# A change to a kernel

A Trainium2 kernel in raw Bass. Each change is traced through the code before it is run; then its result is given, and at the end why.

## The inputs

The reference program's inputs, by name, type and shape:

~~~text
x: float32 [16, 64, 256]
ctx_1024: float32 [16, 1601, 256]
mask_BxS2_bk0: bool [16, 1601]
L0_xattn_g1: float32 [256]
L0_xattn_b1: float32 [256]
L0_xattn_g2: float32 [256]
L0_xattn_b2: float32 [256]
L0_xattn_Wq: float32 [256, 1024]
L0_xattn_Wkv: float32 [256, 2048]
L0_xattn_Wout: float32 [1024, 256]
L0_attn_W_q: float32 [256, 256]
L0_attn_b_q: float32 [256]
L0_attn_W_k: float32 [256, 256]
L0_attn_b_k: float32 [256]
L0_attn_W_v: float32 [256, 256]
L0_attn_b_v: float32 [256]
L0_attn_W_o: float32 [256, 256]
L0_attn_b_o: float32 [256]
L0_ffn_w1: float32 [4, 256, 1024]
L0_ffn_b1: float32 [4, 1024]
L0_ffn_w2: float32 [4, 1024, 256]
L0_ffn_b2: float32 [4, 256]
L0_ffn_wr: float32 [256, 4]
L0_ffn_br: float32 [4]
~~~

## The kernel

This version passes the check below. Parts that the changes do not touch are left out, as marked.

~~~python
from contextlib import ExitStack
import numpy as np
import concourse.bass as bass
from concourse import mybir
ALU = mybir.AluOpType
ACT = mybir.ActivationFunctionType
AX = mybir.AxisListType
F32 = mybir.dt.float32
F32R = mybir.dt.float32r
BF16 = mybir.dt.bfloat16
U8 = mybir.dt.uint8
P = 128
B, L, D = 16, 64, 256
N = 1601
KD = D // P
HX, DX = 16, 64
PAIRS = HX // 2
INNER = HX * DX
E4, HID = 4, 1024
HT = HID // P
ROWS = B * L
RT = ROWS // P
# ... lines 23 to 31 left out
STAT = [*range(1, CH + 1), 0]
QK_RING = 4
WCOLS = {"wout": (0, PAIRS, D), "wqk": (2048, KD, 2 * D), "wvs": (3072, KD, D), "wos": (3584, KD, D)}
# ... lines 35 to 46 stand in the diff
X_AT = {"W": 6, "P3": 10, "N0": 3, "N1": 7, "S4": 6, "S0": 10, "S1": 12}
Y_AT = {"P7": 9, "N2": 0, "N3": 0, "S2": 3, "S3": 3, "H": (3, 3, 5, 6, 8, 9, 10)}
H_CHUNKS = ((13, 0, 1), (2, 3), (4, 5), (6, 7), (8, 9), (10, 11), (12,))
# ... lines 50 to 132 left out
def load_o(sp, to, o_scratch, n, arrived):
    rt, h = n // 2, n % 2
    sp.dma_start(to.rearrange("p b k q n -> p b (k q n)").bitcast(F32),
                 o_scratch[h, :, 2 * rt:2 * rt + 2, :]).then_inc(arrived, 16)
# ... lines 137 to 142 left out
    def __init__(self, off, turn=None):
        self.off, self.turn = off, turn
# ... lines 145 to 157 left out
def wait(eng, sem, batch, k, c):
    assert batch.turn is None or batch.least(k, c) > 0
    if batch.least(k, c) > 0:
        eng.wait_ge(sem, batch.lin(k, c))
# ... lines 162 to 177 left out
def split_pair(pe, out, weights, moving, first, last):
    for n, (a, b) in enumerate(HL3):
        mm = pe.matmul(out, weights(a), moving(b), start=first and n == 0, stop=last and n == 2)
    return mm
class Link:
    def __init__(self, eng, sem, n, each, before):
        self.eng, self.sem, self.n, self.each, self.k = eng, sem, n, each, before
# ... lines 185 to 188 left out
class Context:
    def __init__(self, nc, ins, lat_scratch, qk_scratch, W, ctx):
        def sb(name, shape, dt):
            return ctx.enter_context(nc.sbuf_tensor(name, shape, dt))
        def sem(name):
            return ctx.enter_context(nc.semaphore(name))
        self.W, self.rows, self.mask = W, ins["ctx"], ins["mask"]
# ... lines 196 to 221 left out
    def load_rows(self, sp, n, index, g):
# ... lines 223 to 228 left out
        else:
            sp.dma_start(self.raw[L:P, 12, :], self.rows[index, TAIL:LAST, :]).then_inc(self.rows_in[3], 16)
            sp.dma_start(self.raw[0:L, 12, :], self.lat_scratch[index]).then_inc(self.rows_in[3], 16)
    def load_centre(self, sp, n, index):
        wait(sp, self.keys_done, n, 4, 0)
        wait(sp, self.k_full, n, 8, 0)
        sp.dma_start(self.raw[:, 13, :], self.rows[index, LAST, :].partition_broadcast(P)).then_inc(self.rows_in[4], 16)
# ... lines 236 to 246 left out
    def load_q(self, sp, index):
        sp.dma_start(self.qk32[:, :, :, :, :].rearrange("p a k h l -> p (a k h) l"),
                     self.qk_scratch[:, :, index, :]).then_inc(self.q_in, 16)
    def mask_bias(self, pool, n):
        bias, mask8 = self.W["bias"], self.mask8
# ... lines 252 to 279 left out
        link(eng.tensor_tensor(self.xn0[:, :], self.xn0[:, :], self.W["b1"][:, :], ALU.add))
    def centre(self, eng, n, g):
# ... lines 282 to 294 left out
        eng.tensor_tensor(raw[0:L, 12, :], raw[0:L, 12, :], self.xn0[0:L, :], ALU.subtract).then_inc(self.keys_done, 1)
# ... lines 296 to 303 left out
def block_0(nc, ins, F, W, used, ctx):
    def sb(name, shape, dt):
        return ctx.enter_context(nc.sbuf_tensor(name, shape, dt))
    def sem(name):
        used.append(nc.alloc_semaphore(name))
        return used[-1]
# ... lines 310 to 314 left out
    b2 = sb("b2", [P, D], F32)
# ... lines 316 to 362 left out
    def _(sp):
        sp.dma_start(x[:, :, :], ins["x"].rearrange("(t p) d -> p t d", p=P)).then_inc(x_in, 16)
        sp.dma_start(g2[:, :], ins["g2"].partition_broadcast(P)).then_inc(g2_in, 16)
        sp.dma_start(b2[:, :], ins["b2x"].partition_broadcast(P)).then_inc(g2_in, 16)
# ... lines 367 to 372 left out
        sp.dma_start(W["b1"][:, :], ins["b1x"].partition_broadcast(P)).then_inc(g1_in, 16)
# ... lines 374 to 377 left out
        sp.dma_start(raw_of[2], ins["wv"].rearrange("(k p) n -> p k n", p=P)).then_inc(w_in[2], 16)
# ... lines 379 to 416 left out
        pool.tensor_tensor(W["wv"][:, :, 1, :], raw_of[2], W["wv"][:, :, 0, :].bitcast(F32), ALU.subtract).then_inc(wv_low, 1)
# ... lines 418 to 465 left out
    def _(act):
        def high_weight(n):
            act.wait_ge(w_in[n], 16)
            act.activation(split_of[n][:, :, 0, :], raw_of[n], ACT.Copy).then_inc(wh_done, 1)
        high_weight(0)
        for n in range(4):
            k, half = n % 2, n // 2
            act.wait_ge(lat_full, n + 1)
            act.activation(latT[k][:, 0, half * 512:half * 512 + 512], qk_bank[n][:, :], ACT.Copy).then_inc(lat_high, 1)
# ... lines 475 to 481 left out
        def absorb(m):
# ... lines 483 to 485 left out
            act.activation(qk_stage[m % QK_RING][:, 0, :], qk_bank[2 * (m % 3)][:, :], ACT.Copy).then_inc(qk_even, 1)
# ... lines 487 to 530 left out
def block_1(nc, ins, F, o_scratch, w_scratch, shared, used, ctx):
    W = shared
    def sb(name, shape, dt):
        return ctx.enter_context(nc.sbuf_tensor(name, shape, dt))
    def ps(name):
        return ctx.enter_context(nc.psum_tensor(name, [P, 512], F32))
    def sem(name):
        return ctx.enter_context(nc.semaphore(name))
# ... lines 539 to 577 left out
    def _(sp):
        def load_q_mask(n, index):
# ... lines 580 to 585 left out
            sp.dma_start(F.mask8[:, :], F.mask[index, :].partition_broadcast(P)).then_inc(mask_in, 16)
# ... lines 587 to 590 left out
        def load_w(n, index):
            wait(sp, w_low, n, 1, 0)
            sp.dma_start(w_raw[:, :], ins["wall"][:, index, :]).then_inc(w_raw_in, 16)
        def store_w(n, index):
            wait(sp, w_low, n, 1, 1)
            sp.dma_start(w_scratch[:, :, index, :].rearrange("q p c -> p q c"), w_split[:, :, :].bitcast(F32)).then_inc(w_out, 16)
# ... lines 597 to 644 left out
    def _(act):
        def half(b, events):
            for e in events:
# ... lines 648 to 651 left out
                if kind == "W":
                    wait(act, w_raw_in, b, 16, 16)
                    wait(act, w_out, b, 16, 0)
                    act.activation(w_split[:, 0, :], w_raw[:, :], ACT.Copy).then_inc(w_high, 1)
                if kind == "T":
# ... lines 657 to 659 left out
                    act.activation(probT[:, slot, 0, :], bank[:, :], ACT.Copy).then_inc(t_high, 1)
                if kind == "Q":
# ... lines 662 to 664 left out
                    act.activation(qkT[:, i % 2, :, 0, :], qk32[:, i, :, :, :].rearrange("p k h l -> p k (h l)"),
                                   ACT.Copy).then_inc(q_high, 1)
                if kind == "K":
# ... lines 668 to 672 left out
                    if g == 3:
                        wait(act, x0_done, b, 1, 0)
                        act.activation(x0next[:, k:k + 1], bank[:, at + P:at + P + 1], ACT.Copy).then_inc(x0_next, 1)
                    act.activation(keyT[:, k, 0, a * P:z * P], bank[:, at:at + (z - a) * P], ACT.Copy).then_inc(k_high, 1)
# ... lines 677 to 681 left out
                if kind == "O":
# ... lines 683 to 686 left out
                    for k in range(KD):
                        act.activation(outT[:, k, 0, :], o_bank[k][:, :], ACT.Identity, bias=x0T[:, k:k + 1]).then_inc(out_high, 1)
                if kind == "N":
# ... lines 690 to 696 left out
                    act.activation(val[:, a:z, 0, :], raw[:, a:z, :], ACT.Copy).then_inc(val_high, 1)
# ... lines 698 to 701 left out
    def _(dve):
        def half(b, events):
            for e in events:
# ... lines 705 to 708 left out
                if kind == "T":
                    slot, _ = value_bank(min(e[1], 1), e[2])
                    dve.tensor_tensor(probT[:, slot, 1, :], bank[:, :], probT[:, slot, 0, :].bitcast(F32),
                                      ALU.subtract).then_inc(t_done, 1)
                if kind == "Q":
                    i = e[1]
                    wait(dve, q_high, b, 8, i + 1)
                    dve.tensor_tensor(qkT[:, i % 2, :, 1, :], qk32[:, i, :, :, :].rearrange("p k h l -> p k (h l)"),
                                      qkT[:, i % 2, :, 0, :].bitcast(F32), ALU.subtract).then_inc(q_done, 1)
                if kind == "K":
# ... lines 719 to 722 left out
                    dve.tensor_tensor(keyT[:, k, 1, a * P:z * P], bank[:, at:at + (z - a) * P],
                                      keyT[:, k, 0, a * P:z * P].bitcast(F32), ALU.subtract).then_inc(k_done, 1)
# ... lines 725 to 728 left out
                        dve.tensor_copy(maxes[:, :, 4:5], W["bias"][:, KEYS:KEYS + 1].unsqueeze(1).to_broadcast([P, PAIRS, 1]))
                    if j == 0:
                        dve.tensor_copy(prob[:, i, KEYS:KEYS + 1], W["bias"][:, KEYS:KEYS + 1])
                    wait(dve, score_full, b, 32, 4 * i + j + 1)
                    s = slice(j * QTR, (j + 1) * QTR)
                    apart(dve.tensor_tensor_reduce(out=prob[:, i, s], in0=s_bank[j][:, 0:QTR], in1=W["bias"][:, s],
                                                   scale=1.0, scalar=NEG, op0=ALU.add, op1=ALU.max,
                                                   accum_out=maxes[:, i, j:j + 1]), mask_done).then_inc(score_out, 1)
# ... lines 737 to 768 left out
    def _(pe):
        ident = W["ident"]
        def half(b, events):
            for e in events:
# ... lines 773 to 814 left out
                if kind == "V":
                    h, c = e[1:]
                    slot, _ = value_bank(h, c)
                    if h == 1 and c < 2:
                        pe.wait_ge(t_done, Batch(b.off - 1, b.turn).use(("T", 2, c)) + 1)
# ... lines 820 to 823 left out
                    for k in range(KD):
                        if c == 0:
                            wait(pe, out_done[1 - h], b, 2, k - 1)
                        mm = split_pair(pe, o_bank[k][:, :], lambda q: val[:, c, q, k * P:(k + 1) * P],
                                        lambda q: probT[:, slot, q, :], c == 0, c == CH - 1)
                    mm.then_inc(pv_done, 1)
        periods(pe, lambda b, x, y: (half(b, x), half(b, y)))
def constants(nc, ctx):
    def sb(name, shape, dt):
# ... lines 833 to 838 stand in the diff
            "lat0": late[:, 4096:6144].rearrange("p (q n) -> p q n", q=2),
            "wq": late[:, 0:4096].rearrange("p (k q n) -> p k q n", k=KD, q=2),
            "wk": late_y[:, 0:4096].rearrange("p (a q n) -> p a q n", a=PAIRS, q=2),
            "wqk": late[:, 4096:6144].rearrange("p (k q n) -> p k q n", k=KD, q=2),
# ... lines 843 to 849 stand in the diff
            "headmask": sb("headmask", [P, HM], F32),
            "o_in": [ctx.enter_context(nc.semaphore(f"o2_in{n}")) for n in range(ORING)],
            "c_in": ctx.enter_context(nc.semaphore("c2_in")),
            "x_in": ctx.enter_context(nc.semaphore("x2_in")),
            "o_out": [ctx.enter_context(nc.semaphore(f"o_out{h}")) for h in range(2)],
            "w_out": ctx.enter_context(nc.semaphore("w_out")),
            "self_in": [ctx.enter_context(nc.semaphore(f"self_in{n}")) for n in range(4)],
            "w1_in": ctx.enter_context(nc.semaphore("w1_in")),
# ... lines 858 to 863 stand in the diff
    def sb(name, shape, dt):
        return ctx.enter_context(nc.sbuf_tensor(name, shape, dt))
    return {
        "g1": sb("g1", [P, D], F32),
# ... lines 868 to 874 stand in the diff
        return ctx.enter_context(nc.semaphore(name))
    H, DH = 16, D // 16
    x1 = x2
# ... lines 878 to 880 left out
    wv = sb("wv_self", [P, KD, 2, D], F32R)
# ... lines 882 to 895 left out
    attT = [sb("attT", [P, KD, 2, P], F32R), W["attT"]]
    xn2 = sb("xn2", [P, 2, D], F32)
    st = sb("st2", [P, 2, 2, 6], F32)
# ... lines 899 to 905 stand in the diff
    bqk, bv, bo, rot, causal, vmask, headmask = (W[n] for n in ("bqk", "bv", "bo", "rot", "causal", "vmask", "headmask"))
    w_in, c_in, x_in, o_in = W["self_in"], W["c_in"], W["x_in"], W["o_in"]
# ... lines 908 to 923 stand in the diff
        return (1, 7)[piece % 2] if t < TWO_BANKS else 1
    def heads_of(ap):
# ... lines 926 to 935 left out
    block = ctx.enter_context(nc.Block())
    @block.sync
    def _(sp):
        load_o(sp, units[1], o_scratch, 1, o_in[1])
        load_split(sp, wv, w_scratch, WCOLS["wvs"][0], w_in[2])
        load_o(sp, units[2], o_scratch, 2, o_in[2])
        load_split(sp, wo, w_scratch, WCOLS["wos"][0], w_in[3])
        for n in range(ORING, 2 * RT):
            if n == 2 * RT - 2:
                for h in range(2):
                    sp.wait_ge(W["o_out"][h], 16 * B)
            sp.wait_ge(S["y_full"], 2 * (n - ORING) + 2)
            load_o(sp, units[n % ORING], o_scratch, n, o_in[n % ORING])
            if n == 9:
                sp.dma_start(E["wrraw"][:, :, :], ins["wr"].rearrange("(k p) n -> p k n", p=P)).then_inc(W["r_in"], 16)
                sp.dma_start(E["br"][:, :], ins["br"].partition_broadcast(P)).then_inc(W["b_in"], 16)
                sp.dma_start(E["b1"][:, :, :], ins["b1"].rearrange("e p t -> p e t")).then_inc(W["b_in"], 16)
                sp.dma_start(E["b2"][:, :, :].rearrange("p e d -> p (e d)"), ins["b2e"].partition_broadcast(P)
                             ).then_inc(W["b_in"], 16)
        sp.wait_ge(S["y_full"], 2 * (2 * RT - 2))
        load_split(sp, E["w1"], w_scratch, W1_AT[0], W["w1_in"])
        sp.wait_ge(S["y_full"], 2 * (2 * RT - 1))
        load_split(sp, E["w2"], w_scratch, W2_AT[0], W["w2_in"])
    @block.scalar
    def _(act):
        def run(name, t):
# ... lines 962 to 978 left out
            if name == "b2":
                act.wait_ge(S["r_full"], t + 1)
# ... lines 981 to 983 left out
                act.activation(qT[:, z, :, :], rows[:, 0:2, :], ACT.Copy).then_inc(S["qT_done"], 1)
# ... lines 985 to 987 left out
            if name == "c1m":
                act.wait_ge(S["s_max"], t + 1)
                act.activation(sc[:, z, :, :], sc[:, z, :, :], ACT.Exp, scale=DH ** -0.5).then_inc(S["s_exp"], 1)
            if name == "c2":
                for r in range(2):
# ... lines 993 to 995 left out
                    act.activation(pt[:, z, 4 * r:4 * r + 4, :], bank[(6, 4)[r]][:, :].rearrange("p (a x) -> p a x", a=4),
                                   ACT.Copy).then_inc(S["p_out"], 1)
            if name == "d1":
                act.wait_ge(S["attT_full"], t + 1)
                if t >= 2:
# ... lines 1001 to 1006 stand in the diff
                               ACT.Copy).then_inc(S["xn2T_high"], 1)
        stages(run)
    @block.gpsimd
    def _(pool):
        link = Chain(pool, own["pool"])
# ... lines 1012 to 1016 left out
        def run(name, t):
            z = t % 2
            if name == "a1":
                moments(0, z, t, "a_stat", "a_rstd")
            if (name, t) == ("b1", 0):
                pool.wait_ge(c_in, 16 * 7)
                pool.tensor_tensor(bv[:, :], bv[:, :], vmask[:, :], ALU.mult).then_inc(pool_mask, 1)
                pool.wait_ge(pool_mask, 1)
            if name == "b1":
                pool.wait_ge(S["qk_biased"], t + 1)
                if t >= 2:
                    pool.wait_ge(S["r_full"], t - 1)
                cos, sin = (rot[:, n, :].unsqueeze(1).to_broadcast([P, 64, 8]) for n in range(2))
                src = qk[:, z, :].rearrange("p (a i) -> p a i", i=8)
                link(pool.tensor_tensor(rc[:, z, :].rearrange("p (a i) -> p a i", i=8), src, cos, ALU.mult))
                link(pool.tensor_tensor(rs[:, z, :].rearrange("p (a i) -> p a i", i=8), src, sin, ALU.mult))
                c, s, r = (m[:, z, :].rearrange("p (h two i) -> p h two i", two=2, i=8) for m in (rc, rs, rqk))
                pool.tensor_tensor(r[:, :, 0, :], c[:, :, 0, :], s[:, :, 1, :], ALU.subtract).then_inc(S["rot_done"], 1)
                pool.tensor_tensor(r[:, :, 1, :], s[:, :, 0, :], c[:, :, 1, :], ALU.add).then_inc(S["rot_done"], 1)
                pool.wait_ge(S["v_masked"], t + 1)
                pool.tensor_tensor(vblk[:, z, :, :], vblk[:, z, :, :], bv[:, :].unsqueeze(1).to_broadcast([P, 2, D]), ALU.add
                                   ).then_inc(S["v_done"], 1)
                pool.wait_ge(S["xn_done"], t + 1)
                pool.tensor_tensor(x1[:, t, :], x1[:, t, :], bo[:, :], ALU.add).then_inc(S["x1b_done"], 1)
            if name == "d2":
                moments(1, z, t, "d_stat", "d_rstd")
        stages(run)
    @block.vector
    def _(dve):
# ... lines 1046 to 1048 left out
        def low(to, src, high, done):
            dve.tensor_tensor(to, src, high.bitcast(F32), ALU.subtract).then_inc(S[done], 1)
        def run(name, t):
            z = t % 2
            if name[0] == "y":
                piece = int(name[1])
                dve.wait_ge(S["y_high"], 4 * t + piece + 1)
                for u in range(2):
                    rows = slice(u * L, u * L + L)
                    high, rest = (ysplit[rows, q, 2 * piece:2 * piece + 2, :, :].rearrange("p a b l -> p (a b) l") for q in range(2))
                    last = dve.tensor_tensor(rest, heads_of(bank[y_bank(t, piece)])[rows, :, u, :], high.bitcast(F32), ALU.subtract)
                last.then_inc(S["y_low"], 1)
# ... lines 1061 to 1093 left out
            if name == "c1m":
                dve.wait_ge(S["s_add"], 4 * t + 4)
                link(dve.tensor_reduce(mx[:, z, :], sc[:, z, :, :], AX.X, ALU.max))
                dve.tensor_tensor(sc[:, z, :, :], sc[:, z, :, :], mx[:, z, :].unsqueeze(2).to_broadcast([P, H, L]),
                                  ALU.subtract).then_inc(S["s_max"], 1)
# ... lines 1099 to 1102 left out
            if name == "c3":
                dve.wait_ge(S["sum_done"], t + 1)
                dve.wait_ge(S["pv_full"], t + 1)
                if t >= 2:
                    dve.wait_ge(S["attT_full"], t - 1)
                dve.tensor_tensor(att[:, z, :].rearrange("p (h i) -> p h i", h=H), bank[5][:, 0:D].rearrange("p (h i) -> p h i", h=H),
                                  rsm[:, z, :].unsqueeze(2).to_broadcast([P, H, DH]), ALU.mult).then_inc(S["att_done"], 1)
            if name == "d1":
                dve.wait_ge(S["attT_high"], t + 1)
                low(attT[z][:, :, 1, :], bank[7][:, 0:D].rearrange("p (k x) -> p k x", k=KD), attT[z][:, :, 0, :], "attT_low")
            if name == "d2":
                dve.wait_ge(S["o_full"], t + 1)
                dve.wait_ge(S["x1b_done"], t + 1)
                dve.tensor_tensor(x2[:, t, :], bank[7][:, 0:D], x1[:, t, :], ALU.add).then_inc(S["x2_done"], 1)
                dve.wait_ge(S["x2_done"], t + 1)
                link(dve.bn_stats(st[:, 1, z, :], x2[:, t, :]))
                dve.bn_aggr(mv[:, 1, z, :], st[:, 1, z, :]).then_inc(S["d_stat"], 1)
            if name == "d3n":
                dve.wait_ge(S["d_rstd"], t + 1)
                if t >= 2:
# ... lines 1123 to 1128 stand in the diff
                    xn2T[:, :, 0, t * P:(t + 1) * P], "xn2T_low")
        stages(run)
    @block.tensor
    def _(pe):
        ident = W["ident"]
        def run(name, t):
            z = t % 2
            if name == "a1":
                pe.wait_ge(w_in[0], 32)
                pe.wait_ge(S["y_low"], 4 * t + 4)
# ... lines 1139 to 1146 left out
            if name[0] == "y":
# ... lines 1148 to 1151 left out
                if evicted > 0:
                    pe.wait_ge(S["y_low"], evicted)
# ... lines 1154 to 1187 left out
            if name == "b2":
# ... lines 1189 to 1192 left out
                mm.then_inc(S["r_full"], 1)
# ... lines 1194 to 1224 left out
            if name == "d1":
                pe.wait_ge(S["att_done"], t + 1)
                if t == 0:
                    pe.wait_ge(S["y_low"], 4 * TWO_BANKS)
                if t >= 1:
                    pe.wait_ge(S["xn2T_low"], t)
                for k in range(KD):
                    mm = pe.transpose(bank[7][:, k * P:(k + 1) * P], att[:, z, k * P:(k + 1) * P], ident[:, :])
                mm.then_inc(S["attT_full"], 1)
            if name == "d2":
                pe.wait_ge(S["attT_low"], t + 1)
                pe.wait_ge(w_in[3], 32)
                for k in range(KD):
                    mm = split_pair(pe, bank[7][:, 0:D], lambda q: attT[z][:, k, q, :], lambda q: wo[:, k, q, :],
                                    k == 0, k == KD - 1)
                mm.then_inc(S["o_full"], 1)
            if name == "d3":
                pe.wait_ge(S["xn2_done"], t + 1)
# ... lines 1243 to 1259 stand in the diff
    ones = sb("ones", [P, P], F32)
    diag = sb("diag", [P, RT, P], F32)
# ... lines 1262 to 1269 stand in the diff
    top = sb("top", [P, RT, 1], F32)
# ... lines 1271 to 1284 stand in the diff
    diag_done, gate0_full = sem("diag_done"), sem("gate0_full")
    gate_in = [sem(f"gate_in{n}") for n in range(E4 - 1)]
    dve_step = sem("dve_step3")
    pool_step = sem("pool_step3")
# ... lines 1289 to 1295 stand in the diff
    h_done = sem("h_done")
    y_full = sem("y_full")
    y_out = sem("y_out3")
    c_full, c_done, x2_plus = sem("c_full"), sem("c_done"), sem("x2_plus")
    f_full = sem("f_full")
    fin_done = sem("fin_done")
# ... lines 1302 to 1307 stand in the diff
        sp.wait_ge(gateT_out, 1)
        sp.dma_start(gate_scratch, gate_rows[:, :]).then_inc(gate_in[0], 16)
        sp.wait_ge(gate_in[0], 16)
        for e in range(1, E4):
            sp.dma_start(gate_all[:, e - 1, :],
                         gate_scratch[RT * e:RT * e + RT, :].rearrange("t p -> (t p)").partition_broadcast(P)
                         ).then_inc(gate_in[e - 1], 16)
        for e in range(1, E4):
            sp.wait_ge(h_full, 16 * e)
            load_split(sp, w1, w_scratch, W1_AT[e], w1_in)
            sp.wait_ge(y_full, 4 * e)
            sp.wait_ge(c_step, 16 * e)
            load_split(sp, w2, w_scratch, W2_AT[e], w2_in)
        for t in range(RT):
            sp.wait_ge(fin_done, t + 1)
            sp.dma_start(out[t * P:(t + 1) * P, :], x2[:, t, :]).then_inc(out_done3, 16)
# ... lines 1324 to 1369 stand in the diff
        def link(ins):
            chain[0] += 1
            ins.then_inc(dve_step, 1)
            dve.wait_ge(dve_step, chain[0])
        link(dve.tensor_reduce(top[:, :, :], logit[:, :, :], AX.X, ALU.max))
        dve.tensor_tensor(gate[:, :, :], logit[:, :, :], top[:, :, :].to_broadcast([P, RT, E4]), ALU.subtract
                          ).then_inc(g_max, 1)
        for e in range(E4):
            mine = logit[:, :, e:e + 1]
            link(dve.tensor_tensor(cmp[:, :, :], logit[:, :, :], mine.to_broadcast([P, RT, E4]), ALU.is_gt))
            if e:
                link(dve.tensor_tensor(cmp[:, :, 0:e], logit[:, :, 0:e], mine.to_broadcast([P, RT, e]), ALU.is_ge))
            link(dve.tensor_reduce(rank[:, :, e:e + 1], cmp[:, :, :], AX.X, ALU.add))
        link(dve.tensor_scalar(rank[:, :, :], rank[:, :, :], 2.0, None, ALU.is_lt))
        dve.wait_ge(g_exp, 1)
# ... lines 1385 to 1390 left out
        for t in range(RT):
            dve.tensor_scalar(diag[:, t, :], W["ident"][:, :], gate_e[:, 0, t:t + 1], None, ALU.mult).then_inc(diag_done, 1)
        dve.wait_ge(gb_done, 1)
        for e in experts:
            def gated(m):
                half, t = divmod(m, HT)
                if e.off == 0:
                    dve.wait_ge(gate0_full, half + 1)
                    g = rbank[half][:, :]
# ... lines 1400 to 1406 stand in the diff
                half, t = divmod(m, HT)
                wait(dve, h_high, e, 16, m + 1)
                dve.tensor_tensor(hT[t][:, 1, HALF[half]], hid[m % HRING], hT[t][:, 0, HALF[half]].bitcast(F32),
                                  ALU.subtract).then_inc(h_done, 1)
            for m in range(2 * HT + 2):
                if m < 2 * HT:
# ... lines 1413 to 1415 left out
            if e.off == 0:
                dve.wait_ge(sum_ready, 2)
            wait(dve, w2_in, e, 32, 32)
            for n in range(2 * HT):
                t, q = n // 2, n % 2
                if n or e.off:
                    dve.wait_ge(c_step, 2 * HT * e.off + n)
# ... lines 1423 to 1426 left out
        dve.tensor_tensor(csum[:, :], csum[:, :], rbank[0][:, 0:D], ALU.add).then_inc(c_done, 1)
        dve.wait_ge(x2_plus, 1)
        for t in range(RT):
            dve.wait_ge(f_full, t + 1)
            dve.tensor_tensor(x2[:, t, :], x2[:, t, :], rbank[(t + 1) % 2][:, 0:D], ALU.add).then_inc(fin_done, 1)
    @block.gpsimd
    def _(pool):
# ... lines 1434 to 1440 left out
        pool.wait_ge(b_in, 48)
        link(pool.tensor_tensor(b2[:, 0, :], b2[:, 0, :], b2[:, 1, :], ALU.add))
        link(pool.tensor_tensor(b2[:, 2, :], b2[:, 2, :], b2[:, 3, :], ALU.add))
        pool.tensor_tensor(csum[:, :], b2[:, 0, :], b2[:, 2, :], ALU.add).then_inc(sum_ready, 1)
        pool.wait_ge(c_done, 1)
        pool.tensor_tensor(x2[:, :, :], x2[:, :, :], csum[:, :].unsqueeze(1).to_broadcast([P, RT, D]), ALU.add
                           ).then_inc(x2_plus, 1)
# ... lines 1448 to 1467 stand in the diff
            mm.then_inc(h_full, 1)
        def project(e, half, k):
            for t in range(HT):
                if k == 0:
                    wait(pe, h_done, e, 16, 8 * half + t + 1)
                mm = split_pair(pe, ybank[half][k][:, :], lambda q: w2[:, t, q, k * P:(k + 1) * P],
                                lambda q: hT[t][:, q, HALF[half]], e.off == 0 and t == 0, e.off == E4 - 1 and t == HT - 1)
            mm.then_inc(y_full, 1)
        def give_back(t):
# ... lines 1477 to 1482 left out
            for k in range(KD):
                mm = pe.transpose(rbank[(t + 1) % 2][:, k * P:(k + 1) * P], ysum[:, half, k, (t % 4) * P:(t % 4 + 1) * P],
                                  ident[:, :])
# ... lines 1486 to 1495 stand in the diff
                    mm.then_inc(gateT_full, 1)
                if e.off == 0 and m == GATE_AT[1]:
                    pe.wait_ge(sum_ready, 1)
                    for half in range(2):
                        pe.wait_ge(diag_done, 4 * half + 4)
                        for t in range(4):
                            mm = pe.matmul(rbank[half][:, t * P:(t + 1) * P], ones[:, :], diag[:, 4 * half + t, :],
                                           start=True, stop=True)
                        mm.then_inc(gate0_full, 1)
            wait(pe, w2_in, e, 32, 32)
            if e.off == 0:
                pe.wait_ge(logit_done, 1)
                pe.wait_ge(gateT_out, 1)
            for half in range(2):
                for k in range(KD):
                    project(e, half, k)
                    if e.off == E4 - 1 and (half, k) == (0, 1):
                        pe.wait_ge(c_step, 2 * HT * E4)
                        pe.matmul(rbank[0][:, 0:D], ones[:, :], cacc[:, :], start=True, stop=True).then_inc(c_full, 1)
# ... lines 1515 to 1519 left out
def build(nc, ins, out, lat_scratch, qk_scratch, o_scratch, w_scratch, gate_scratch):
    with ExitStack() as ctx:
        W = constants(nc, ctx)
        with ExitStack() as cross:
# ... lines 1524 to 1526 left out
            with ExitStack() as c:
                block_0(nc, ins, F, X, used, c)
# ... lines 1529 to 1543 stand in the diff
    def flat(name):
        return np.ascontiguousarray(inputs[name])
    def lay(a):
# ... lines 1547 to 1551 left out
    half = np.arange(8, dtype=np.float32)
# ... lines 1553 to 1555 left out
    w1, w2 = flat("L0_ffn_w1"), flat("L0_ffn_w2")
    split = [flat("L0_xattn_Wout"), np.concatenate([flat("L0_attn_W_q")[order], flat("L0_attn_W_k")[order]], 0).T,
# ... lines 1558 to 1574 left out
    in_map, ins = {}, {}
    for name, a in arrays.items():
        in_map[f"in_{name}"] = a
        ins[name] = nc.dram_tensor(f"in_{name}", a.shape, mybir.dt.from_np(a.dtype), kind="ExternalInput").ap()
# ... lines 1579 to 1581 left out
    o_scratch = nc.dram_tensor("o_scratch", (2, P, B, KD * 2 * 512), F32, kind="Internal").ap()
    w_scratch = nc.dram_tensor("w_scratch", (2, P, B, WPART), F32, kind="Internal").ap()
    gate_scratch = nc.dram_tensor("gate_scratch", (E4 * RT, P), F32, kind="Internal").ap()
# ... lines 1585 to 1587 left out
~~~

## The check

Each version is built for the chip and then run in the instruction-level simulator with its race detector on. The run must end, and the outputs must be finite and agree with the reference within bounds. A version can fail by a data race, a semaphore race, a deadlock, NaN or inf, wrong values, a read of memory that it has not written, or a refusal by the build. The simulator fills memory that was never written with NaN and refuses most reads of bytes that still belong to an earlier tile.

## Change 1, to the kernel above

~~~diff
--- before.py
+++ after.py
@@ -35,12 +35,14 @@
 W1_AT, W2_AT = [4096 + 4096 * e for e in range(E4)], [6144 + 4096 * e for e in range(E4)]
 WALL = 4096 + 4096 * E4
 WPART = WALL // B
-HRING = 12
+HRING = 16
+LOGITS_AT = 256
 ORING = 3
 TWO_BANKS = 4
 S_BANK = (4, 5, 6, 3)
 HM = 2
-GATE_AT = (6, 7)
+GATE_AT = (12, 13)
+GELUS = (0, 8, 1, 2, 9, 3, 4, 10, 5, 6, 11, 7, 12, 13, 14, 15)
 HL3 = ((0, 0), (0, 1), (1, 0))
 X_UNITS = (0, 0, 0, 3, 4, 2, 0, 3, 0, 2, 0, 0, 0)
 Y_UNITS = (0, 2, 2, 2, 2, 3, 0, 2, 0, 0, 0, 0, 0)
@@ -833,6 +835,9 @@
         return ctx.enter_context(nc.sbuf_tensor(name, shape, dt))
     late = sb("late", [P, KD * 2 * KEYS], F32R)
     late_y = sb("late_y", [P, 4096], F32R)
+    with ExitStack() as same:
+        hid0 = same.enter_context(nc.sbuf_tensor("hid0", [P, HT, 512], F32))
+    wv = sb("wv", [P, KD, 2, INNER], F32R)
     return {"keyT": late[:, :].rearrange("p (k q n) -> p k q n", k=KD, q=2),
             "wout": late[:, 0:4096].rearrange("p (k q n) -> p k q n", k=PAIRS, q=2),
             "hT": [t[:, 2048 * r:2048 * r + 2048].rearrange("p (q n) -> p q n", q=2) for t, n in ((late, 3), (late_y, 2)) for r in range(n)],
@@ -843,7 +848,7 @@
             "w_split": late_y[:, 0:2 * WPART].rearrange("p (q n) -> p q n", q=2),
             "attT": late[:, 6144:6656].rearrange("p (k q n) -> p k q n", k=KD, q=2),
             "o_home": late_y[:, :].rearrange("p (b k q n) -> p b k q n", b=2, k=KD, q=2),
-            "wv": sb("wv", [P, KD, 2, INNER], F32R),
+            "wv": wv, "hid0": hid0,
             "stage": sb("stage", [P, CH + 1, D], F32),
             "bqk": sb("bqk", [P, 2 * D], F32), "bv": sb("bv", [P, D], F32), "bo": sb("bo", [P, D], F32),
             "rot": sb("rot", [P, 2, 8], F32), "causal": sb("causal", [P, L], F32), "vmask": sb("vmask", [P, D], F32),
@@ -858,6 +863,10 @@
             "w2_in": ctx.enter_context(nc.semaphore("w2_in")),
             "r_in": ctx.enter_context(nc.semaphore("r_in")),
             "b_in": ctx.enter_context(nc.semaphore("b_in")),
+            "h_full": ctx.enter_context(nc.semaphore("h_full")),
+            "h_raw": ctx.enter_context(nc.semaphore("h_raw")),
+            "logit_full": ctx.enter_context(nc.semaphore("logit_full")),
+            "wr": sb("wr", [P, KD, 2, E4], F32R),
             "ident": ctx.enter_context(nc.sbuf_tensor("ident", [P, P], F32)),
             "neghalf": ctx.enter_context(nc.sbuf_tensor("neghalf", [P, 16], F32))}
 def shared(nc, ctx):
@@ -868,7 +877,7 @@
         "b1": sb("b1", [P, D], F32),
         "bias": sb("bias", [P, KEYS + 1], BF16),
     }
-def block_2(nc, ins, o_scratch, w_scratch, x2, xn2T, E, W, ctx):
+def block_2(nc, ins, o_scratch, w_scratch, bank, x2, xn2T, E, W, ctx):
     def sb(name, shape, dt):
         return ctx.enter_context(nc.sbuf_tensor(name, shape, dt))
     def sem(name):
@@ -899,7 +908,6 @@
     mv = sb("mv2", [P, 2, 2, 2], F32)
     ve = sb("ve2", [P, 2, 2], F32)
     rstd = sb("rstd2", [P, 2, 2], F32)
-    bank = [ctx.enter_context(nc.psum_tensor(f"bank2_{n}", [P, 512], F32)) for n in range(8)]
     wout, wqk, xin = W["wout"], W["wqk"], W["stage"]
     units = [W["o_home"], E["w1"][:, :, :, :].rearrange("p k q n -> p (k q n)").rearrange("p (b k q n) -> p b k q n", b=2, k=KD, q=2),
              E["w2"][:, :, :, :].rearrange("p k q n -> p (k q n)").rearrange("p (b k q n) -> p b k q n", b=2, k=KD, q=2)]
@@ -908,16 +916,19 @@
     pool_mask = sem("pool_mask")
     names = ("y_full y_high y_low x1_full x1_done a_stat a_rstd xn_done xnT_full xnT_high xnT_low qk_full v_full qk_biased v_masked "
              "rot_done v_done x1b_done r_full qT_done s_add s_full s_max s_exp sum_done p_full p_out pv_full att_done "
-             "attT_full attT_high attT_low o_full x2_done d_stat d_rstd xn2_done xn2T_full xn2T_high xn2T_low").split()
+             "attT_full attT_high attT_low o_full x2_done d_stat d_rstd xn2_done xn2T_full xn2T_high xn2T_low wr_high wr_low").split()
     S = {n: sem(n) for n in names}
     own = {n: sem(f"own_{n}") for n in ("dve", "pool")}
     def stages(run):
         for s in range(-2, RT + 3):
             for name, lag in (("d3n", 3), ("a2n", 0), ("a1", -1), ("b2", 1), ("y0", -2), ("d3", 3), ("a2", 0), ("c1", 1),
                               ("y1", -2), ("d1", 2), ("b1", 0), ("c1m", 1), ("b1v", 0), ("d2", 2), ("y2", -2), ("c2", 1),
-                              ("y3", -2), ("c3", 1)):
+                              ("y3", -2), ("e", 3), ("c3", 1)):
                 if 0 <= s - lag < RT:
                     run(name, s - lag)
+                if (s, name) in HIDDEN_AT:
+                    run("f", HIDDEN_AT.index((s, name)))
+    HIDDEN_AT = ((6, "d2"), (7, "b2"), (7, "d2"), (8, "b2"), (8, "d2"), (9, "d3"), (9, "d1"), (9, "d2"))
     def twice(ap):
         return ap.rearrange("p (a l) -> p a l", l=L).unsqueeze(2).to_broadcast([P, 2 * KD, 2, L])
     def y_bank(t, piece):
@@ -1001,6 +1012,13 @@
                     act.wait_ge(S["o_full"], t - 1)
                 act.activation(attT[z][:, :, 0, :], bank[7][:, 0:D].rearrange("p (k x) -> p k x", k=KD), ACT.Copy
                                ).then_inc(S["attT_high"], 1)
+            if name == "f":
+                act.wait_ge(W["h_full"], t + 1)
+                act.wait_ge(W["b_in"], 48)
+                act.activation(W["hid0"][:, t, :], bank[1][:, :], ACT.Identity, bias=E["b1"][:, 0, t:t + 1]).then_inc(W["h_raw"], 1)
+            if (name, t) == ("d3", 2):
+                act.wait_ge(W["r_in"], 16)
+                act.activation(W["wr"][:, :, 0, :], E["wrraw"][:, :, :], ACT.Copy).then_inc(S["wr_high"], 1)
             if name == "d3":
                 act.wait_ge(S["xn2T_full"], t + 1)
                 act.activation(xn2T[:, :, 0, t * P:(t + 1) * P], bank[7][:, 0:D].rearrange("p (k x) -> p k x", k=KD),
@@ -1123,6 +1141,10 @@
                     dve.wait_ge(S["xn2T_full"], t - 1)
                 dve.tensor_scalar(xn2[:, z, :], x2[:, t, :], mv[:, 1, z, 0:1], rstd[:, 1, z:z + 1], ALU.subtract, ALU.mult
                                   ).then_inc(S["xn2_done"], 1)
+            if (name, t) == ("d3", 2):
+                dve.wait_ge(S["wr_high"], 1)
+                dve.tensor_tensor(W["wr"][:, :, 1, :], E["wrraw"][:, :, :], W["wr"][:, :, 0, :].bitcast(F32), ALU.subtract
+                                  ).then_inc(S["wr_low"], 1)
             if name == "d3":
                 dve.wait_ge(S["xn2T_high"], t + 1)
                 low(xn2T[:, :, 1, t * P:(t + 1) * P], bank[7][:, 0:D].rearrange("p (k x) -> p k x", k=KD),
@@ -1243,17 +1265,36 @@
                 for k in range(KD):
                     mm = pe.transpose(bank[7][:, k * P:(k + 1) * P], xn2[:, z, k * P:(k + 1) * P], ident[:, :])
                 mm.then_inc(S["xn2T_full"], 1)
+            if name == "e":
+                pe.wait_ge(S["xn2T_low"], t + 1)
+                pe.wait_ge(S["wr_low"], 1)
+                for k in range(KD):
+                    mm = split_pair(pe, bank[5][:, LOGITS_AT + E4 * t:LOGITS_AT + E4 * t + E4],
+                                    lambda q: xn2T[:, k, q, t * P:(t + 1) * P], lambda q: W["wr"][:, k, q, :],
+                                    k == 0, k == KD - 1)
+                mm.then_inc(W["logit_full"], 1)
+            if name == "f":
+                pe.wait_ge(W["w1_in"], 32)
+                pe.wait_ge(S["xn2T_low"], RT // 2)
+                if t == 0:
+                    pe.wait_ge(S["y_low"], 4 * RT)
+                else:
+                    pe.wait_ge(W["h_raw"], t)
+                for k in range(KD):
+                    mm = split_pair(pe, bank[1][:, :], lambda q: E["w1"][:, k, q, t * P:(t + 1) * P],
+                                    lambda q: xn2T[:, k, q, 0:512], k == 0, k == KD - 1)
+                mm.then_inc(W["h_full"], 1)
         stages(run)
-def block_3(nc, ins, out, w_scratch, gate_scratch, x2, xn2T, E, W, ctx):
+def block_3(nc, ins, out, w_scratch, gate_scratch, bank, x2, xn2T, E, W, ctx):
     def sb(name, shape, dt):
         return ctx.enter_context(nc.sbuf_tensor(name, shape, dt))
     def sem(name):
         return ctx.enter_context(nc.semaphore(name))
-    w1, w2, b1, b2, br, wrraw = (E[name] for name in ("w1", "w2", "b1", "b2", "br", "wrraw"))
+    w1, w2, b1, b2, br = (E[name] for name in ("w1", "w2", "b1", "b2", "br"))
     gb = sb("gb", [P, E4, HT], F32)
-    own = sb("hid", [P, HRING - 7, 512], F32)
+    own = sb("hid", [P, 1, 512], F32)
     kept = W["stage"][:, :, :].rearrange("p c d -> p (c d)").rearrange("p (r n) -> p r n", r=7)
-    hid = [t[:, r, :] for t, n in ((kept, 7), (own, HRING - 7)) for r in range(n)]
+    hid = [t[:, r, :] for t, n in ((W["hid0"], HT), (kept, 7), (own, 1)) for r in range(n)]
     hT = W["hT"] + [sb(f"hT{t}", [P, 2, ROWS], F32R) for t in range(HT - 5)]
     cacc = sb("cacc", [P, D], F32)
     csum = sb("csum", [P, D], F32)
@@ -1262,8 +1303,6 @@
     gate_all = sb("gate_all", [P, E4 - 1, ROWS], F32)
     gate_rows = sb("gate_rows", [E4 * RT, P], F32)
     ysum = sb("ysum", [P, 2, KD, 512], F32)
-    wr = sb("wr", [P, KD, 2, E4], F32R)
-    rT = sb("rT", [E4, ROWS], F32)
     logit = sb("logit", [P, RT, E4], F32)
     rank = sb("rank", [P, RT, E4], F32)
     cmp = sb("cmp", [P, RT, E4], F32)
@@ -1271,14 +1310,9 @@
     gate = sb("gate", [P, RT, E4], F32)
     gate_e = sb("gate_e", [P, E4, RT], F32)
     gsum = sb("gsum", [P, RT, 1], F32)
-    hbank = [ctx.enter_context(nc.psum_tensor(f"hbank{n}", [P, 512], F32)) for n in range(2)]
-    ybank = [[ctx.enter_context(nc.psum_tensor(f"ybank{n}{k}", [P, 512], F32)) for k in range(KD)] for n in range(2)]
-    rbank = [ctx.enter_context(nc.psum_tensor(f"rbank{n}", [P, 512], F32)) for n in range(2)]
-    rT_bank, logit_bank, gate_bank = ybank[0], ybank[1][0], ybank[1][1]
-    r_in, b_in, w1_in, w2_in = W["r_in"], W["b_in"], W["w1_in"], W["w2_in"]
-    wr_high, wr_done = sem("wr_high"), sem("wr_done")
-    rT_full, rT_out = sem("rT_full"), sem("rT_out")
-    r_full = sem("router_full")
+    hbank, ybank, rbank = bank[0:2], [bank[2:4], bank[4:6]], bank[6:8]
+    logit_bank, gate_bank = bank[5][:, LOGITS_AT:LOGITS_AT + RT * E4], bank[4]
+    b_in, w1_in, w2_in = W["b_in"], W["w1_in"], W["w2_in"]
     logit_done = sem("logit_done")
     g_max, g_exp, g_done = sem("g_max"), sem("g_exp"), sem("g_done")
     gateT_full, gateT_out = sem("gateT_full"), sem("gateT_out")
@@ -1289,7 +1323,7 @@
     sum_ready = sem("sum_ready")
     c_step = sem("c_step")
     gb_done = sem("gb_done")
-    h_full = sem("h_full")
+    h_full = W["h_full"]
     h_gelu = sem("h_gelu")
     h_gated = sem("h_gated")
     h_high = sem("h_high")
@@ -1302,6 +1336,8 @@
     out_done3 = sem("out_done3")
     experts = [Batch(e) for e in range(E4)]
     HALF = [slice(half * 512, half * 512 + 512) for half in range(2)]
+    def gelus(e, m):
+        return (GELUS.index(m) if e.off == 0 else m) + 1
     block = ctx.enter_context(nc.Block())
     @block.sync
     def _(sp):
@@ -1324,46 +1360,47 @@
         sp.wait_ge(out_done3, 16 * RT)
     @block.scalar
     def _(act):
-        act.wait_ge(r_in, 16)
-        act.activation(wr[:, :, 0, :], wrraw[:, :, :], ACT.Copy).then_inc(wr_high, 1)
-        for half in range(2):
-            act.wait_ge(rT_full, half + 1)
-            act.activation(rT[:, HALF[half]], rT_bank[half][0:E4, :], ACT.Copy).then_inc(rT_out, 1)
+        act.wait_ge(g_max, 1)
+        act.activation(gate[:, :, :], gate[:, :, :], ACT.Exp).then_inc(g_exp, 1)
         act.wait_ge(b_in, 48)
         act.activation(gb[:, :, :], b1[:, :, :], ACT.Gelu).then_inc(gb_done, 1)
         for e in experts:
-            lag = HRING - 3 if e.off == 0 else 3
             def gelu(m):
-                z, t = m % HRING, m % HT
-                wait(act, h_full, e, 16, m + 1)
-                wait(act, h_done, e, 16, m + 1 - HRING)
-                act.activation(hid[z], hbank[m % 2][:, :], ACT.Gelu, bias=b1[:, e.off, t:t + 1]).then_inc(h_gelu, 1)
+                t = m % HT
+                if e.off == 0 and m < HT:
+                    act.wait_ge(W["h_raw"], m + 1)
+                    act.activation(hid[m], hid[m], ACT.Gelu).then_inc(h_gelu, 1)
+                else:
+                    wait(act, h_full, e, 16, m + 1)
+                    wait(act, h_done, e, 16, m + 1 - HRING)
+                    act.activation(hid[m % HRING], hbank[m % 2][:, :], ACT.Gelu, bias=b1[:, e.off, t:t + 1]).then_inc(h_gelu, 1)
             def high(m):
                 half, t = divmod(m, HT)
                 wait(act, h_gated, e, 16, m + 1)
                 act.activation(hT[t][:, 0, HALF[half]], hid[m % HRING], ACT.Copy).then_inc(h_high, 1)
-            for m in range(2 * HT + lag):
-                if m < 2 * HT:
+            if e.off == 0:
+                for m in GELUS:
+                    if m == 14:
+                        act.wait_ge(gateT_full, 1)
+                        act.activation(gate_rows[:, :], gate_bank[0:E4 * RT, 0:P], ACT.Copy).then_inc(gateT_out, 1)
                     gelu(m)
-                if e.off == 0 and m == 2:
-                    act.wait_ge(g_max, 1)
-                    act.activation(gate[:, :, :], gate[:, :, :], ACT.Exp).then_inc(g_exp, 1)
-                if e.off == 0 and m == 8:
-                    act.wait_ge(gateT_full, 1)
-                    act.activation(gate_rows[:, :], gate_bank[0:E4 * RT, 0:P], ACT.Copy).then_inc(gateT_out, 1)
-                if m >= lag:
-                    high(m - lag)
+                for m in range(2 * HT):
+                    high(m)
+            else:
+                for m in range(2 * HT + 3):
+                    if m < 2 * HT:
+                        gelu(m)
+                    if m >= 3:
+                        high(m - 3)
         for half in range(2):
             for k in range(KD):
                 act.wait_ge(y_full, 4 * E4 - 4 + 2 * half + k + 1)
                 act.activation(ysum[:, half, k, :], ybank[half][k][:, :], ACT.Copy).then_inc(y_out, 1)
     @block.vector
     def _(dve):
-        dve.wait_ge(wr_high, 1)
-        dve.tensor_tensor(wr[:, :, 1, :], wrraw[:, :, :], wr[:, :, 0, :].bitcast(F32), ALU.subtract).then_inc(wr_done, 1)
-        dve.wait_ge(r_full, 1)
+        dve.wait_ge(W["logit_full"], RT)
         dve.wait_ge(b_in, 48)
-        dve.tensor_tensor(logit[:, :, :], logit_bank[:, 0:RT * E4].rearrange("p (t e) -> p t e", e=E4),
+        dve.tensor_tensor(logit[:, :, :], logit_bank.rearrange("p (t e) -> p t e", e=E4),
                           br[:, :].unsqueeze(1).to_broadcast([P, RT, E4]), ALU.add).then_inc(logit_done, 1)
         dve.wait_ge(logit_done, 1)
         chain = [0]
@@ -1400,7 +1437,7 @@
                 else:
                     dve.wait_ge(gate_in[e.off - 1], 32 if e.off == 1 else 16)
                     g = gate_all[:, e.off - 1, HALF[half]]
-                wait(dve, h_gelu, e, 16, m + 1)
+                wait(dve, h_gelu, e, 16, gelus(e, m))
                 dve.scalar_tensor_tensor(out=hid[m % HRING], in0=hid[m % HRING], scalar=gb[:, e.off, t:t + 1], in1=g,
                                          op0=ALU.subtract, op1=ALU.mult).then_inc(h_gated, 1)
             def low(m):
@@ -1448,20 +1485,10 @@
     @block.tensor
     def _(pe):
         ident = W["ident"]
-        pe.wait_ge(wr_done, 1)
-        for side in range(2):
-            for k in range(KD):
-                mm = split_pair(pe, rT_bank[side][0:E4, :], lambda q: wr[:, k, q, :],
-                                lambda q: xn2T[:, k, q, HALF[side]], k == 0, k == KD - 1)
-            mm.then_inc(rT_full, 1)
-        def logits():
-            for t in range(RT):
-                pe.wait_ge(rT_out, 1 + t // 4)
-                mm = pe.transpose(logit_bank[:, t * E4:(t + 1) * E4], rT[:, t * P:(t + 1) * P], ident[0:E4, 0:E4])
-            mm.then_inc(r_full, 1)
         def hidden(e, m):
             half, t = divmod(m, HT)
-            wait(pe, h_gelu, e, 16, m - 1)
+            if m >= 2 and (e.off > 0 or m >= HT + 2):
+                wait(pe, h_gelu, e, 16, gelus(e, m - 2))
             for k in range(KD):
                 mm = split_pair(pe, hbank[m % 2][:, :], lambda q: w1[:, k, q, t * P:(t + 1) * P],
                                 lambda q: xn2T[:, k, q, HALF[half]], k == 0, k == KD - 1)
@@ -1486,10 +1513,8 @@
             mm.then_inc(f_full, 1)
         for e in experts:
             wait(pe, w1_in, e, 32, 32)
-            for m in range(2 * HT):
+            for m in range(HT if e.off == 0 else 0, 2 * HT):
                 hidden(e, m)
-                if e.off == 0 and m == 1:
-                    logits()
                 if e.off == 0 and m == GATE_AT[0]:
                     pe.wait_ge(g_done, 1)
                     mm = pe.transpose(gate_bank[0:E4 * RT, 0:P], gate_e[:, :, :].rearrange("p e t -> p (e t)"), ident[:, :])
@@ -1529,15 +1554,16 @@
             with ExitStack() as c:
                 block_1(nc, ins, F, o_scratch, w_scratch, X, used, c)
         with ExitStack() as kept:
+            bank = [kept.enter_context(nc.psum_tensor(f"late_bank{n}", [P, 512], F32)) for n in range(8)]
             x2 = kept.enter_context(nc.sbuf_tensor("x2", [P, RT, D], F32))
             xn2T = kept.enter_context(nc.sbuf_tensor("xn2T", [P, KD, 2, ROWS], F32R))
             E = {name: kept.enter_context(nc.sbuf_tensor("ffn_" + name, shape, dt)) for name, shape, dt in (
                 ("w1", [P, KD, 2, HID], F32R), ("w2", [P, HT, 2, D], F32R), ("wrraw", [P, KD, E4], F32), ("br", [P, E4], F32),
                 ("b1", [P, E4, HT], F32), ("b2", [P, E4, D], F32))}
             with ExitStack() as c:
-                block_2(nc, ins, o_scratch, w_scratch, x2, xn2T, E, W, c)
+                block_2(nc, ins, o_scratch, w_scratch, bank, x2, xn2T, E, W, c)
             with ExitStack() as c:
-                block_3(nc, ins, out, w_scratch, gate_scratch, x2, xn2T, E, W, c)
+                block_3(nc, ins, out, w_scratch, gate_scratch, bank, x2, xn2T, E, W, c)
 def kernel(**inputs):
     import concourse.bacc as bacc
     from concourse.bass_utils import run_bass_kernel_spmd
~~~

### Trace

1. The diff, hunk by hunk.
 - Constants: HRING 12 to 16, LOGITS_AT = 256, GATE_AT (12, 13), and a GELUS order.
 - `constants`: `hid0` is allocated and released, then `wv`. New semaphores h_full, h_raw and logit_full, and a new buffer `wr`.
 - `block_2` signature: takes `bank` instead of allocating it.
 - `stages`: new "e" (lag 3) between "y3" and "c3", and "f" at eight points. S gains wr_high and wr_low.
 - Scalar, block 2: "f" evicts bank 1 to hid0; `wr` high half at ("d3", 2).
 - Vector, block 2: `wr` low half at ("d3", 2).
 - Tensor, block 2: "e" writes logits to bank 5; "f" writes hidden tiles to bank 1.
 - `block_3`: `hid` becomes 8 + 7 + 1 slots; banks become views; the router setup is gone.
 - Scalar, vector and tensor of block 3: new gelu order, `gelus(e, m)` waits, and hidden(8..15) only for expert 0.
 - `build`: eight `late_bank` tensors kept over both blocks.

2. Space and alias. `hid0` is 8 * 512 * 4 = 16384 bytes per partition; `wv` is 2 * 2 * 1024 * 4 = 16384. Allocated from the same released place, they coincide. Does anything need `wv` once hid0 is written? The printed `W["wv"]` lines are in block_0. Some block_1 and block_2 lines are left out; as for block_1, hid0 is first written in a later block. `wr` costs 2 * 2 * 4 * 4 = 64 bytes, and `hid` in block 3 shrinks by four slots of 2 KiB. No pressure shows.

3. PSUM. `late_bank` is eight [P, 512] F32 tensors, 8 * 2 KiB, the whole 16 KiB per partition. The block_2 and block_3 allocations it replaces are removed. In block 3, hbank = banks 0 and 1, ybank = 2..5, rbank = 6 and 7; logits sit in bank 5 and the gate transpose in bank 4. `project` for expert 0 comes after waits on `logit_done` and `gateT_out`, so both are read before ybank overwrites them.

4. Legality of the new operands. "e" has 128 stationary columns and 4 moving columns; its output is `bank[5][:, 256 + 4t : 260 + 4t]`, for t = 7 columns 284..287, inside the bank. "f" writes 512 fp32, one bank. The scalar engine reads PSUM and writes SBUF with a [P, 1] bias. All legal.

5. Stage "f" order. HIDDEN_AT[0] is (6, "d2"). In stage 6, "d3" with t = 3 precedes "d2", so `xn2T_low` can reach 4 = RT // 2. The y pieces have t = s + 2, and t = 7 falls at s = 5, so `y_low` 32 is available. `load_split` of w1 waits `y_full` 28, and 28 means o units 0..13 are consumed; unit 13 % 3 = 1 is the last that used w1. The next "f" waits `h_raw` t, the eviction of bank 1. The eight pairs occur in index order: stage 9 has "d3", "d1", "d2" in that order. Taken alone, "f" is sound.

6. Stage "e": trips. The rule is `run(name, s - lag)` with lag 3, so e(0) is at s = 3, e(1) at s = 4, e(2) at s = 5, and e(7) at s = 10. On the tensor queue it waits
 `pe.wait_ge(S["xn2T_low"], t + 1)` and `pe.wait_ge(S["wr_low"], 1)`.
 For e(0) the first needs d3(0), also stage 3 and earlier in the list: available. Who gives the second?

7. The printed increment of `wr_low` is on the vector engine, under `if (name, t) == ("d3", 2):`, after `dve.wait_ge(S["wr_high"], 1)`. "d3" has lag 3, so t = 2 means s = 5. The scalar write of the high half, which increments `wr_high`, is under the same condition, also s = 5. So the tensor engine at stage 3 asks for something that vector and scalar issue only at stage 5. Can those engines get to stage 5 while tensor stands still?

8. Vector queue from stage 3 onwards. Its last entry in stage 3 is "c3" with t = 2: `dve.wait_ge(S["pv_full"], t + 1)`, that is 3. The tensor lines for `pv_full` are left out, so the test is repeated where both sides are printed. In stage 4 vector runs d2 with t = 4 - 2 = 2: `dve.wait_ge(S["o_full"], t + 1)`, so 3. The printed increment is on the tensor engine, `mm.then_inc(S["o_full"], 1)`, once per "d2", whose t = 2 is in stage 4. On tensor that is after e(0) in stage 3. Before e(0), only d2(0) at s = 2 and d2(1) at s = 3 have run, so `o_full` stops at 2.

9. Could the scalar engine help? Its d1 with t = 2 is in stage 4 and has `act.wait_ge(S["attT_full"], t + 1)`, 3. `attT_full` rises in tensor's d1; before e(0) it has run d1(0) at s = 2 and d1(1) at s = 3, so 2. Scalar stops in stage 4 at the latest and never issues the `wr_high` copy of stage 5.

10. Could tensor pass e(0) some other way? The wait has no condition on t, and `S` is created inside block_2, so no earlier block raises `wr_low`. Scalar, gpsimd, vector and tensor walk the same `stages` loop in program order. Nor can a later instruction overtake: the Trainium skill's tensor page lets LDWEIGHTS be pulled ahead of MATMULs, but MATMULs stay in program order, so d2(2)'s matmul cannot complete ahead of the held e(0).
 The cycle: tensor e(0) needs vector d3(2); vector d3(2) follows vector d2(2), which needs `o_full` 3; that comes from tensor d2(2), behind e(0). It holds on every schedule.

11. Is bank 5 otherwise safe under "e"? Vector's "c3" of stage s - 1 reads bank 5 and raises `att_done`; tensor's "d1" of stage s waits for that before "e". The scores in bank 5, through S_BANK, have their eviction lines left out. No conflict shows in the printed lines.

12. Block 3 expert 0, briefly. hidden(10) waits gelus(8) = 2, hidden(11) waits 5, hidden(12) 8, hidden(13) 11, hidden(14) 13, hidden(15) 14. Scalar's gate copy sits before gelu(14) and waits `gateT_full`, raised after hidden(12); hidden(13) needs only gelu(11). All high(m) follow the 16 gelus, and HRING = 16 keeps every slot. `h_full` reaches 8 in block 2 and 16 after hidden(15), matching SP's `16 * e`. No second cycle.

13. Weighing. Steps 2 to 5, 11 and 12 show no earlier fault in the printed lines. Steps 6 to 10 give a certain one: the router weights are split at d3(2), stage 5, but first demanded at e(0), stage 3, with tensor work of stage 4 between them on the path. Nothing finite or wrong can be output, since block 2 never ends. The forecast is a deadlock, first met at e(0).

Verdict before the run: it deadlocks (chance of passing: 3 in 100).

### Result

The version deadlocked.

~~~text
DeadlockException: Deadlock detected!
simulate(): machine quiescent with 19 timeline(s) still parked — deadlock:
  Core 0: PE waits for DVE, DVE waits for PE.
  The program has branches, so an instruction said to be still to come may never run.
  Core 0: PE is stuck at I-7966 (Matmult, kernel.py:182): wr_low (Sem204) is 0 and must be >= 1. DVE I-7025 (TensorTensor, kernel.py:1146) would add 1, but comes 46 instructions after I-6948, where DVE is stuck.
  Core 0: DVE is stuck at I-6948 (EventSemaphore, just before kernel.py:1126): pv_full (Sem190) is 2 and must be >= 3. PE I-7989 (Matmult, k
~~~

## Trying a fix

Steps 6 to 10 found this fault: PE holds e(0) at wr_low 0 of 1. The message stops DVE slightly earlier than step 8's proof, at c3(2) with pv_full 2 of 3; its PE entry is cut. The split must be issued at d3(0), before e(0).

~~~diff
--- before.py
+++ after.py
@@ -1017,5 +1017,5 @@
                 act.wait_ge(W["b_in"], 48)
                 act.activation(W["hid0"][:, t, :], bank[1][:, :], ACT.Identity, bias=E["b1"][:, 0, t:t + 1]).then_inc(W["h_raw"], 1)
-            if (name, t) == ("d3", 2):
+            if (name, t) == ("d3", 0):
                 act.wait_ge(W["r_in"], 16)
                 act.activation(W["wr"][:, :, 0, :], E["wrraw"][:, :, :], ACT.Copy).then_inc(S["wr_high"], 1)
@@ -1142,5 +1142,5 @@
                 dve.tensor_scalar(xn2[:, z, :], x2[:, t, :], mv[:, 1, z, 0:1], rstd[:, 1, z:z + 1], ALU.subtract, ALU.mult
                                   ).then_inc(S["xn2_done"], 1)
-            if (name, t) == ("d3", 2):
+            if (name, t) == ("d3", 0):
                 dve.wait_ge(S["wr_high"], 1)
                 dve.tensor_tensor(W["wr"][:, :, 1, :], E["wrraw"][:, :, :], W["wr"][:, :, 0, :].bitcast(F32), ALU.subtract
~~~

Both halves of the split now come in stage 3, before e(0). The new risk is `r_in`: its load follows `y_full` 14, which the y pieces of t = 3 give in stage 1, so no cycle returns. No space or count changes. What remains is a hidden fault in left-out lines, chiefly other uses of banks 1 and 5 beside "f" and the logits. Chance of passing: 82 in 100.

The patched version passed the check.

The run confirms that splitting at d3(0) cures the deadlock and that nothing behind it trips the check; the patched version was not run on a chip. The cause's "must be issued at d3(0)" is too narrow: a later place in both queues, reached before the waits held up by e(0), would do too, such as d1(1). Stage 1 for `y_full` 14 rests on left-out increments.

## Why change 1 failed

The rule comes from the code: each engine but sync walks `stages` in one program order, and e(0) waits for `wr_low` without a condition on t, so both halves of the split must be reachable without tensor work behind e(0). Before the change they stood at the head of block 3's scalar and vector queues, ahead of any wait on tensor. A chip would likely hang too: the waits are real semaphores, and the Trainium skill's page on hangs names unsatisfiable waits as a cause.

The trace in hindsight. The forecast of a deadlock was right. Steps 6 and 7 set out the late producer, and steps 8 to 10 closed the cycle. Step 8 quoted the very wait where the vector engine stuck but, as the tensor lines are not printed, closed the cycle through `o_full` in stage 4. That cycle holds from printed lines; the run stops one link earlier, in stage 3. Step 11 rested partly on left-out lines; the patched version's pass shows that the simulator raised no objection there, and nothing about a chip.

To carry over. When a stage with a lag is inserted into a pipeline that every engine walks in one order, compute the stage in which each awaited value is produced and the stage of its first wait, and check whether the producer's queue must first pass a wait that the new stage holds up.
